# A change to a kernel

A Trainium2 kernel in raw Bass. Each change is traced through the code before it is run; then its result is given, and at the end why.

## The inputs

The reference program's inputs, by name, type and shape:

~~~text
L0_attn_hidden_states: float32 [1, 2048, 256]
L0_attn_in_proj_w: float32 [256, 8512]
L0_attn_conv_w: float32 [4352, 4]
L0_attn_conv_b: float32 [4352]
L0_attn_dt_bias: float32 [64]
L0_attn_A_log: float32 [64]
L0_attn_D_param: float32 [64]
L0_attn_norm_w: float32 [4096]
L0_attn_out_proj_w: float32 [4096, 256]
L0_ffn_lut: float32 [16]
L0_ffn_gate_idx: int32 [688, 256]
L0_ffn_up_idx: int32 [688, 256]
L0_ffn_down_idx: int32 [256, 688]
~~~

## The kernel

This version passes the check below. Parts that the changes do not touch are left out, as marked.

~~~python
from contextlib import ExitStack
import concourse.bass as bass
from concourse import mybir
F32 = mybir.dt.float32
F32R = mybir.dt.float32r
I32 = mybir.dt.int32
ALU = mybir.AluOpType
ACT = mybir.ActivationFunctionType
P = 128
L = 2048
D = 256
KT = D // P
INTER = 688
MT = -(-INTER // P)
LUT = 16
H, HP, N = 64, 64, 128
DI = H * HP
TT = 512
NT = L // TT
CH = P
NC = L // CH
CPT = TT // CH
PAIRS = H // 2
TAPS = 4
EPS = 1e-5
def split_matmul(nc, out, l_hi, l_lo, r_hi, r_lo, start, stop, skip=False):
    nc.tensor.matmul(out, l_hi, r_hi, start=start, stop=False, skip_group_check=skip)
    nc.tensor.matmul(out, l_hi, r_lo, start=False, stop=False, skip_group_check=skip)
    return nc.tensor.matmul(out, l_lo, r_hi, start=False, stop=stop, skip_group_check=skip)
class LayerNorm:
# ... lines 31 to 38 left out
        self.step = sem(name + "_vector_step")
# ... lines 40 to 46 left out
    def chain(self, dve, ins):
        self.steps += 1
        ins.then_inc(self.step, 1)
        dve.wait_ge(self.step, self.steps)
    def stats_of(self, s):
        self.nc.vector.bn_stats(self.stats[:, s, :], self.x[:, s, :]).then_inc(self.step, 1)
        self.steps += 1
    def vector_stats(self, dve):
        nc = self.nc
        dve.wait_ge(self.step, self.steps)
        for s in range(NC):
            last = nc.vector.bn_aggr(self.mv[:, s, :], self.stats[:, s, :])
        self.chain(dve, last)
        nc.vector.tensor_scalar(self.ve[:], self.mv[:, :, 1], EPS, None, ALU.add).then_inc(self.var_ready, 1)
    def vector_normalise(self, dve):
        rsqrt_from_sqrt(self.nc, dve, self.sd, self.ve, self.rstd, self.t, self.sd_ready, self.chain)
        for s in range(NC):
            self.nc.vector.tensor_scalar(self.xn[:, s, :], self.x[:, s, :], self.mv[:, s, 0:1],
                                         self.rstd[:, s:s + 1], ALU.subtract, ALU.mult).then_inc(self.norm_done, 1)
    def scalar_sqrt(self, act):
        act.wait_ge(self.var_ready, 1)
        self.nc.scalar.activation(self.sd[:], self.ve[:], ACT.Sqrt).then_inc(self.sd_ready, 1)
    def tensor_transpose(self, pe):
        nc, rings = self.nc, len(self.banks)
        for g in range(NT):
            if g >= rings:
                pe.wait_ge(self.lo_done, KT * (g - rings + 1))
            for s in range(CPT * g, CPT * g + CPT):
                pe.wait_ge(self.norm_done, s + 1)
                for kt in range(KT):
                    c = (s % CPT) * P
                    last = nc.tensor.transpose(self.banks[g % rings][kt][:, c:c + P],
                                               self.xn[:, s, kt * P:(kt + 1) * P], self.ident[:])
            last.then_inc(self.transposed, 1)
    def scalar_hi(self, act):
        for g in range(NT):
            act.wait_ge(self.transposed, g + 1)
            for kt in range(KT):
                self.nc.scalar.activation(self.hi[:, kt, g * TT:(g + 1) * TT],
                                          self.banks[g % len(self.banks)][kt], ACT.Copy).then_inc(self.hi_done, 1)
    def vector_lo(self, dve):
        for g in range(NT):
            for kt in range(KT):
                dve.wait_ge(self.hi_done, KT * g + kt + 1)
                self.nc.vector.tensor_tensor(self.lo[:, kt, g * TT:(g + 1) * TT],
                                             self.banks[g % len(self.banks)][kt],
                                             self.hi[:, kt, g * TT:(g + 1) * TT].bitcast(F32),
                                             ALU.subtract).then_inc(self.lo_done, 1)
def rsqrt_from_sqrt(nc, dve, sd, ve, rstd, t, sd_ready, chain):
    dve.wait_ge(sd_ready, 1)
    chain(dve, nc.vector.reciprocal(rstd[:], sd[:]))
    chain(dve, nc.vector.tensor_tensor(t[:], rstd[:], rstd[:], ALU.mult))
    chain(dve, nc.vector.tensor_tensor(t[:], t[:], ve[:], ALU.mult))
    chain(dve, nc.vector.tensor_scalar(t[:], t[:], -0.5, 1.5, ALU.mult, ALU.add))
    chain(dve, nc.vector.tensor_tensor(rstd[:], rstd[:], t[:], ALU.mult))
class Ffn:
# ... lines 103 to 123 left out
        def down(T, m):
            pe.wait_ge(self.lo_done, T * MT + m + 2)
            if m == 0:
                pe.wait_ge(self.x_done, T + 1)
            for s in range(CPT):
                out = self.down[s // 2][:, (s % 2) * D:(s % 2 + 1) * D]
                last = split_matmul(nc, out, self.hh[:, m, s * P:(s + 1) * P], self.hl[:, m, s * P:(s + 1) * P],
                                    self.w["down_hi"][:, m, :], self.w["down_lo"][:, m, :],
                                    start=(m == 0 and s % 2 == 0), stop=(m == MT - 1), skip=True)
            last.then_inc(self.slot_free, 1)
            return last
# ... lines 135 to 152 left out
        def hi(T, m):
            act.wait_ge(self.h_done, T * MT + m + 3)
            act.wait_ge(self.slot_free, T * MT + m + 1)
            nc.scalar.activation(self.hh[:, m, :], self.h[:, m % 3, :], ACT.Copy).then_inc(self.hi_done, 1)
# ... lines 157 to 164 left out
    def vector(self, dve):
        nc = self.nc
        dve.sem_inc(self.h_done, 2)
        def lo(T, m):
            dve.wait_ge(self.hi_done, T * MT + m + 1)
            nc.vector.tensor_tensor(self.hl[:, m, :], self.h[:, m % 3, :], self.hh[:, m, :].bitcast(F32),
                                    ALU.subtract).then_inc(self.lo_done, 1)
        with dve.Fori(0, NT) as T:
            for m in range(MT):
                dve.wait_ge(self.silu_done, T * MT + m + 3)
                dve.wait_ge(self.up_done, T * MT + m + 1)
                dve.wait_ge(self.lo_done, T * MT + max(m - 2, 0) + 1)
                nc.vector.tensor_tensor(self.h[:, m % 3, :], self.up[m % 2], self.sg[:, m % 2, :],
                                        ALU.mult).then_inc(self.h_done, 1)
                if m >= 1:
                    lo(T, m - 1)
# ... lines 181 to 186 left out
            last.then_inc(self.x_done, 1)
    def pool(self, pool):
        pool.sem_inc(self.slot_free, MT)
        pool.sem_inc(self.lo_done, 1)
        pool.sem_inc(self.x_done, 1)
def macaron(nc, x, w_in, conv_w, conv_b, dt_bias, a_log, d_param, norm_w, w_out, lut, gate_idx, up_idx, down_idx, out):
# ... lines 193 to 195 left out
    X_COL, B_COL, DT_COL = DI, 2 * DI, 2 * DI + 2 * N
    ctx = ExitStack()
    sem = lambda name: ctx.enter_context(nc.semaphore(name))
    def scope():
        stack = ExitStack()
        return stack, (lambda name, shape, dt: stack.enter_context(nc.sbuf_tensor(name, shape, dt)))
    x1_dram = nc.dram_tensor("x1_scratch", (P, NC, D), F32, kind="Internal").ap()
    cum_dram = nc.dram_tensor("cum_scratch", (H, L), F32, kind="Internal").ap()
    e_dram = nc.dram_tensor("e_scratch", (H, L), F32, kind="Internal").ap()
    ffn_w_shapes = {"gate": [P, KT, MT * P], "up": [P, KT, MT * P], "down": [P, MT, D]}
    w_dram = {n + part: nc.dram_tensor(n + part + "_scratch", tuple(shape), F32, kind="Internal").ap()
              for n, shape in ffn_w_shapes.items() for part in ("_hi", "_lo")}
    psum = ctx.enter_context(nc.psum_tensor("psum", [P, 8, TT], F32))
# ... lines 209 to 215 left out
    PART = NC * 2
    CUM, DT, TO_END, CHUNK_DECAY = range(0, 4 * PART, PART)
    D_AT, NORM_AT, CONV_AT = 4 * PART, 4 * PART + 1, 4 * PART + 2
    BIAS_AT = CONV_AT + TAPS
    HEAD = 1
    ROW = HEAD + BIAS_AT + 1
    table_dram = nc.dram_tensor("table_scratch", (P, PAIRS, ROW), F32, kind="Internal").ap()
    st, sb = scope()
# ... lines 224 to 245 left out
    ORDER = ("gate", "up", "down")
    dec_bank = {"gate": 0, "up": 3, "down": 0}
    def dec_psum(n):
        return psum[:, dec_bank[n]:dec_bank[n] + 3, :].rearrange("p b c -> p (b c)")
    with nc.Block() as block:
        @block.sync
        def _(sp):
# ... lines 253 to 261 left out
            for i, n in enumerate(ORDER):
                sp.wait_ge(w_hi_done, i + 1)
                sp.wait_ge(w_lo_done, i + 1)
                for part in ("_hi", "_lo"):
                    sp.dma_start(w_dram[n + part], w[n + part][:].bitcast(F32)).then_inc(spilled, 16)
            sp.wait_ge(ffn1.x_done, NT + 1)
            sp.dma_start(x1_dram, x_res[:]).then_inc(spilled, 16)
            sp.wait_ge(spilled, 16 * (2 * len(ORDER) + 1))
        @block.gpsimd
        def _(pool):
            nc.gpsimd.memset(idx["gate"][:, MT - 1, :], -1).then_inc(pad_done, 1)
            nc.gpsimd.memset(idx["up"][:, MT - 1, :], -1).then_inc(pad_done, 1)
            nc.gpsimd.memset(idx["down"][:, :, INTER:], -1).then_inc(pad_done, 1)
            nc.gpsimd.memset(ident[:], 0.0).then_inc(const_done, 1)
            nc.gpsimd.memset(upper[:], 1.0).then_inc(const_done, 1)
            nc.gpsimd.memset(ones[:], 1.0).then_inc(const_done, 1)
            pool.wait_ge(const_done, 3)
            nc.gpsimd.affine_select(out=ident[:], in_=ident[:], compare_op=ALU.not_equal, fill=1.0, base=0,
                                    pattern=[[-1, P]], channel_multiplier=1).then_inc(const_done, 1)
# ... lines 281 to 298 left out
        def _(dve):
# ... lines 300 to 306 left out
            def pick(i, n):
                dve.wait_ge(idx_in[n], 32 if n != "down" else 16)
                for k in range(LUT):
                    step = i * LUT + k
                    if step >= 2:
                        dve.wait_ge(picked_used, step - 1)
                    nc.vector.tensor_scalar(picked[:, step % 2, :], idx[n][:].rearrange("p a b -> p (a b)"), float(k),
                                            lut_sb[:, k:k + 1], ALU.is_equal, ALU.mult).then_inc(picked_done, 1)
            def weights_lo(i, n):
                dve.wait_ge(w_hi_done, i + 1)
                nc.vector.tensor_tensor(w[n + "_lo"][:].rearrange("p a b -> p (a b)"), dec_psum(n),
                                        w[n + "_hi"][:].rearrange("p a b -> p (a b)").bitcast(F32),
                                        ALU.subtract).then_inc(w_lo_done, 1)
# ... lines 320 to 326 left out
            ffn1.vector(dve)
            dve.wait_ge(ffn1.x_done, NT + 1)
            for s in range(NC):
                ln2.stats_of(s)
# ... lines 331 to 334 left out
        def _(pe):
            pe.wait_ge(const_done, 5)
            ln1.tensor_transpose(pe)
            for i, n in enumerate(ORDER):
# ... lines 339 to 341 left out
                for k in range(LUT):
                    step = i * LUT + k
                    pe.wait_ge(picked_done, step + 1)
                    for c in range(cols):
                        for r in range(rows):
# ... lines 347 to 357 left out
    acc_scope, sb = scope()
    mixed = sb("mixed", [P, KT, L], F32)
    squares = sb("squares", [P, L], F32)
    shared_scope, sb = scope()
    CT = sb("CT", [P, L], F32)
    B_tok = sb("B_tok", [P, NC, N], F32)
    CB = sb("CB", [P, NC, CH], F32)
    st, sb = scope()
# ... lines 366 to 400 left out
    def part(at):
        return table[:, :, HEAD + at:HEAD + at + PART].rearrange("p k (c h) -> p c k h", h=2)
    by_pair = lambda t: t.rearrange("p c (k h) -> p c k h", h=2)
    two_banks = lambda b: psum[:, b:b + 2, :].rearrange("p b (c h) -> p (b c) h", h=H)
    with nc.Block() as block:
        @block.sync
        def _(sp):
# ... lines 408 to 411 left out
            with nc.allow_non_contiguous_dma(reason="small per-channel vectors"):
# ... lines 413 to 418 left out
                for half in range(2):
                    sp.dma_start(table[half * HP:(half + 1) * HP, :, HEAD + D_AT],
                                 d_pairs[half].partition_broadcast(HP)).then_inc(chan_in, 16)
            sp.wait_ge(cumT_done, 2 * NT)
            sp.dma_start(cum_dram, cumT[:]).then_inc(cum_out, 16)
            sp.dma_start(e_dram, eT[:]).then_inc(cum_out, 16)
# ... lines 425 to 428 left out
            sp.wait_ge(cum_out, 48)
        @block.gpsimd
        def _(pool):
            nc.gpsimd.memset(raw[:, :, 0:TAPS - 1], 0.0).then_inc(raw_pad, 1)
            nc.gpsimd.memset(table[:, :, 0], 0.0).then_inc(dt_stored, 1)
            nc.gpsimd.memset(squares[:], 0.0)
            nc.gpsimd.memset(mixed[:], 0.0)
        @block.scalar
        def _(act):
# ... lines 438 to 443 left out
            nc.scalar.activation(ez[:], ez[:], ACT.Exp).then_inc(ez_ready, 1)
            for g in range(2 * NT):
                act.wait_ge(bc_proj, g + 1)
                bc, t = divmod(g, NT)
                nc.scalar.activation(raw[:, bc, TAPS - 1 + t * TT:TAPS - 1 + (t + 1) * TT], bank(g % 4),
                                     ACT.Copy).then_inc(bc_evac, 1)
            act.wait_ge(ez1_ready, 1)
# ... lines 451 to 455 left out
            nc.scalar.activation(part(TO_END), by_pair(end_arg[:]), ACT.Exp).then_inc(decays_done, 1)
            act.wait_ge(bc_step, 2 * TAPS)
            nc.scalar.activation(conv[:, 0, :], conv[:, 0, :], ACT.Silu).then_inc(bc_ready, 1)
            nc.scalar.activation(CT[:], conv[:, 1, :], ACT.Silu).then_inc(bc_ready, 1)
            for g in range(NT):
                act.wait_ge(B_turned, g + 1)
                nc.scalar.activation(B_tok[:, g * CPT:(g + 1) * CPT, :],
                                     bank(g).rearrange("p (c n) -> p c n", n=N), ACT.Copy).then_inc(B_tok_done, 1)
            for g in range(NT):
                act.wait_ge(cum_turned, g + 1)
                nc.scalar.activation(cumT[:, g * TT:(g + 1) * TT], psum[0:H, 4 + g, :], ACT.Copy).then_inc(cumT_done, 1)
                nc.scalar.activation(eT[:, g * TT:(g + 1) * TT], psum[0:H, 4 + g, :], ACT.Exp).then_inc(cumT_done, 1)
        @block.vector
        def _(dve):
            steps = [0]
            def chain(ins):
                steps[0] += 1
                ins.then_inc(prep_step, 1)
                dve.wait_ge(prep_step, steps[0])
# ... lines 475 to 478 left out
            dve.wait_ge(vec_in, 32)
            chain(nc.vector.tensor_tensor(z[:], two_banks(4), dt_bias_sb[:].unsqueeze(1).to_broadcast([P, NC, H]), ALU.add))
            chain(nc.vector.tensor_scalar(zmax[:], z[:], 0.0, None, ALU.max))
            nc.vector.scalar_tensor_tensor(ez[:], zmax[:], -2.0, z[:], ALU.mult, ALU.add).then_inc(na_ready, 1)
            dve.wait_ge(ez_ready, 1)
            nc.vector.tensor_scalar(ez1[:], ez[:], 1.0, None, ALU.add).then_inc(ez1_ready, 1)
            dve.wait_ge(ez1_ready, 1)
            chain(nc.vector.scalar_tensor_tensor(z[:], ez1[:], -1.0, ez[:], ALU.add, ALU.subtract))
            chain(nc.vector.tensor_tensor(zmax[:], zmax[:], z[:], ALU.subtract))
            dve.wait_ge(ln_ready, 1)
            chain(nc.vector.tensor_tensor(dt[:], lnz[:], zmax[:], ALU.add))
            dve.wait_ge(a_ready, 1)
            nc.vector.scalar_tensor_tensor(dA[:], dt[:], -1.0, a_exp[:].unsqueeze(1).to_broadcast([P, NC, H]),
                                           ALU.mult, ALU.mult).then_inc(dA_ready, 1)
            nc.vector.tensor_copy(part(DT), by_pair(dt[:])).then_inc(dt_stored, 1)
            dve.wait_ge(raw_pad, 1)
            dve.wait_ge(conv_in, 32)
            dve.wait_ge(bc_evac, 2 * NT)
            for tap in range(TAPS):
                for bc in range(2):
                    if tap == 0:
                        ins = nc.vector.tensor_scalar(conv[:, bc, :], raw[:, bc, 0:L], conv_bc[:, bc, 0:1],
                                                      bias_bc[:, bc:bc + 1], ALU.mult, ALU.add)
                    else:
                        dve.wait_ge(bc_step, 2 * (tap - 1) + bc + 1)
                        ins = nc.vector.scalar_tensor_tensor(conv[:, bc, :], raw[:, bc, tap:tap + L],
                                                             conv_bc[:, bc, tap:tap + 1], conv[:, bc, :],
                                                             ALU.mult, ALU.add)
                    ins.then_inc(bc_step, 1)
                if tap == 1:
                    dve.wait_ge(cum_psum, 1)
                    nc.vector.tensor_copy(cum[:], two_banks(6)).then_inc(cum_ready, 1)
                    dve.wait_ge(cum_ready, 1)
                    dve.wait_ge(total_psum, 1)
                    nc.vector.tensor_tensor(end_arg[:], two_banks(4), cum[:], ALU.subtract).then_inc(end_arg_ready, 1)
            for g in range(NT):
                dve.wait_ge(CB_psum, g + 1)
                nc.vector.tensor_tensor(CB[:, g * CPT:(g + 1) * CPT, :], bank(g).rearrange("p (c i) -> p c i", i=CH),
                                        upper[:].unsqueeze(1).to_broadcast([P, CPT, CH]), ALU.mult).then_inc(CB_done, 1)
        @block.tensor
        def _(pe):
# ... lines 520 to 525 left out
            last.then_inc(dt_proj, 1)
            for g in range(2 * NT):
                bc, t = divmod(g, NT)
                if g >= 4:
                    pe.wait_ge(bc_evac, g - 3)
                for kt in range(KT):
                    last = split_matmul(nc, bank(g % 4), w_bc_hi[:, kt, bc * N:(bc + 1) * N],
                                        w_bc_lo[:, kt, bc * N:(bc + 1) * N], xT_hi[:, kt, t * TT:(t + 1) * TT],
                                        xT_lo[:, kt, t * TT:(t + 1) * TT], start=(kt == 0), stop=(kt == KT - 1))
                last.then_inc(bc_proj, 1)
            pe.wait_ge(dA_ready, 1)
            half = NC // 2
            for b in range(2):
                last = nc.tensor.matmul(bank(6 + b), upper[:], dA[:, b * half:(b + 1) * half, :], start=True, stop=True)
            last.then_inc(cum_psum, 1)
            for b in range(2):
                last = nc.tensor.matmul(bank(4 + b), ones[:], dA[:, b * half:(b + 1) * half, :], start=True, stop=True)
            last.then_inc(total_psum, 1)
            pe.wait_ge(end_arg_ready, 1)
            pe.wait_ge(decays_done, 2)
            for g in range(NT):
                for c in range(CPT):
                    last = nc.tensor.transpose(psum[0:H, 4 + g, c * CH:(c + 1) * CH], cum[:, g * CPT + c, :], ident[:])
                last.then_inc(cum_turned, 1)
            pe.wait_ge(bc_ready, 2)
            for g in range(NT):
                for c in range(CPT):
                    tok = (g * CPT + c) * CH
                    last = nc.tensor.transpose(bank(g)[:, c * N:(c + 1) * N], conv[:, 0, tok:tok + CH], ident[:])
                last.then_inc(B_turned, 1)
            for g in range(NT):
                pe.wait_ge(B_tok_done, g + 1)
                for c in range(CPT):
                    tok = (g * CPT + c) * CH
                    last = nc.tensor.matmul(bank(g)[:, c * CH:(c + 1) * CH], conv[:, 0, tok:tok + CH],
                                            CT[:, tok:tok + CH], start=True, stop=True)
                last.then_inc(CB_psum, 1)
    st.close()
    st, sb = scope()
    GP = 4
    GROUPS = PAIRS // GP
    SLOTS = GP * NT
    xw_raw = sb("xw_raw", [P, 2, KT, P], F32)
    gw_raw = sb("gw_raw", [P, KT, GP * P], F32)
    xw_hi = sb("xw_hi", [P, KT, GP * P], F32R)
    xw_lo = sb("xw_lo", [P, KT, GP * P], F32R)
    gw_hi = sb("gw_hi", [P, KT, GP * P], F32R)
    gw_lo = sb("gw_lo", [P, KT, GP * P], F32R)
    wo_raw = sb("wo_raw", [P, 2, D], F32)
    wo = sb("wo", [P, GP, D], F32)
    halo = sb("halo", [P, 2, GP, TAPS - 1], F32)
    xs = sb("xs", [P, 8, TT], F32)
    sg = sb("sg", [P, 8, TT], F32)
    xdt = sb("xdt", [P, 4, CPT, 2, HP], F32)
    xend = sb("xend", [P, 2, CPT, 2, HP], F32)
    cum_row = sb("cum_row", [P, 2, 2, TT], F32)
    e_row = sb("e_row", [P, 2, TT], F32)
    M = sb("M", [P, 4, 2, TT], F32)
    carry = sb("carry", [P, 2, GP, 2, HP], F32)
    inner = sb("inner", [P, 2, CPT - 1, 2, HP], F32)
    zero_state = sb("zero_state", [P, 2, HP], F32)
    hid = sb("hid", [P, 2, TT], F32)
    sq = sb("sq", [P, TT], F32)
    row = sb("row", [P, 2, GP, NORM_AT], F32)
    conv_row = sb("conv_row", [P, 2, GP, ROW - HEAD - NORM_AT], F32)
    TAP_AT = 1
    names = ("zeroed x_proj x_evac conv_step conv_done xs_done g_proj g_evac sg_done x_turned xdt_done xend_done "
             "states_done scan_step off_done off_scaled relu_done exp_done M_done diag_done v_done hid_done sq_done squares_done "
             "out_done mixed_done xw_hi_done xw_lo_done gw_in gw_hi_done gw_lo_done wo_done")
    (zeroed, x_proj, x_evac, conv_step, conv_done, xs_done, g_proj, g_evac, sg_done, x_turned, xdt_done, xend_done,
     states_done, scan_step, off_done, off_scaled, relu_done, exp_done, M_done, diag_done, v_done, hid_done, sq_done, squares_done,
     out_done, mixed_done, xw_hi_done, xw_lo_done, gw_in, gw_hi_done, gw_lo_done, wo_done) = [
        sem("loop_" + n) for n in names.split()]
    cum_in, e_in, xw_in, wo_in = [[sem(f"{n}{i}") for i in range(2)] for n in ("cum_in", "e_in", "xw_in", "wo_in")]
    row_in, conv_row_in = [[[sem(f"{n}{i}_{j}") for j in range(GP)] for i in range(2)] for n in ("row_in", "conv_row_in")]
    X_BANK, XT_BANK, ST_BANK, Y_BANK, G_BANK, OUT_BANK = 0, 2, 3, 4, 5, 6
    per_slot = [x_proj, x_evac, conv_done, xs_done, g_proj, g_evac, sg_done, x_turned, xdt_done, xend_done,
                states_done, off_done, off_scaled, relu_done, exp_done, M_done, diag_done, v_done, hid_done, sq_done, squares_done,
                out_done]
    AHEAD = 16
    TILES_AHEAD = 2
    def nth(G, v):
        return G * SLOTS + (v + 1 + AHEAD)
    def scans(G, v, c, h):
        g, u = divmod(v, SLOTS)
        return G * 120 + (g * 120 + 8 * u - 2 * max(u - 12, 0) + 2 * c + h + 1)
    def at_slot(v):
        return v % GP, v // GP % NT
    def tile(t):
        return slice(t * TT, (t + 1) * TT)
    def live(u, ahead, last):
        return u + ahead >= 0 and not (last and u + ahead >= SLOTS)
    def group_of(G, v):
        return G + v // SLOTS
    def loaded(G, v):
        return (group_of(G, v) // 2 + 1) * 16
    def per_chunk_head(G, at, v):
        j, t = at_slot(v)
        at += t * CPT * 2
        return (row[:, group_of(G, v) % 2, j, at:at + CPT * 2].rearrange("p (c h) -> p c h", h=2).unsqueeze(3)
                .to_broadcast([P, CPT, 2, HP]))
    def scalar_of(G, v, at, chunk=0, h=0):
        return row[:, group_of(G, v) % 2, v % GP, at + 2 * chunk + h:at + 2 * chunk + h + 1]
    def tap_of(G, v, tap):
        return conv_row[:, group_of(G, v) % 2, v % GP, TAP_AT + tap:TAP_AT + tap + 1]
    def run(eng, slot):
        for u in range(-8, 0):
            slot(0, u, False)
        for G in range(GROUPS):
            for u in range(SLOTS):
                slot(G, u, G == GROUPS - 1)
    with nc.Block() as block:
        @block.sync
        def _(sp):
            def at(value):
                return value if isinstance(value, int) else sp.snap(value)
            def load_x_weights(G, j):
                col = at(G * (GP * P) + X_COL + j * P)
                if j >= 2:
                    sp.wait_ge(xw_lo_done, G * GP + j - 1)
                elif not (isinstance(G, int) and G == 0):
                    sp.wait_ge(xw_lo_done, G * GP + j - 1)
                sp.dma_start(xw_raw[:, j % 2], w_in_t[:, :, bass.ds(col, P)]).then_inc(xw_in[j % 2], 16)
            def load_g_weights(G):
                half = GP * P // 2
                col = [at(G * (GP * P) + h * half) for h in range(2)]
                if not (isinstance(G, int) and G == 0):
                    sp.wait_ge(gw_lo_done, G * 2)
                for h in (1, 0):
                    sp.dma_start(gw_raw[:, :, h * half:(h + 1) * half],
                                 w_in_t[:, :, bass.ds(col[h], half)]).then_inc(gw_in, 16)
            def load_wo(G, j):
                r = at(G * (GP * P) + j * P)
                if j >= 2 or not (isinstance(G, int) and G == 0):
                    sp.wait_ge(wo_done, G * GP + j - 1)
                sp.dma_start(wo_raw[:, j % 2], w_out[bass.ds(r, P), :]).then_inc(wo_in[j % 2], 16)
            def load_row(G, j):
                pair = G * GP + j
                if G >= 2:
                    sp.wait_ge(v_done, nth(G - 1, j - GP))
                sp.dma_start(row[:, G % 2, j, :], table_dram[:, pair:pair + 1, HEAD:HEAD + NORM_AT]
                             .rearrange("p o r -> p (o r)")).then_inc(row_in[G % 2][j], 16)
            def load_conv_row(G, j):
                pair = G * GP + j
                if G >= 2:
                    sp.wait_ge(conv_done, nth(G - 1, j - GP))
                sp.dma_start(conv_row[:, G % 2, j, :], table_dram[:, pair:pair + 1, HEAD + NORM_AT:ROW]
                             .rearrange("p o r -> p (o r)")).then_inc(conv_row_in[G % 2][j], 16)
            def load_cum(G, v):
                j, t = at_slot(v)
                head = [at(G * (2 * GP) + (v // SLOTS * GP + j) * 2 + h) for h in range(2)]
                sp.wait_ge(relu_done, nth(G, v - 2))
                for h in range(2):
                    sp.dma_start(cum_row[:, v % 2, h, :],
                                 cum_dram[bass.ds(head[h], 1), tile(t)].partition_broadcast(P)
                                 .rearrange("p o t -> p (o t)")).then_inc(cum_in[v % 2], 16)
            def load_e(G, v):
                j, t = at_slot(v)
                head = [at(G * (2 * GP) + (v // SLOTS * GP + j) * 2 + h) for h in range(2)]
                sp.wait_ge(off_scaled, nth(G, v - 2))
                for h in range(2):
                    sp.dma_start(e_row[h * HP:(h + 1) * HP, v % 2, :],
                                 e_dram[bass.ds(head[h], 1), tile(t)].partition_broadcast(HP)
                                 .rearrange("p o t -> p (o t)")).then_inc(e_in[v % 2], 16)
# ... lines 690 to 702 left out
            def slot(G, u, last):
                if live(u, 5, last):
                    load_cum(G, u + 5)
                if live(u, 4, last):
                    load_e(G, u + 4)
                if u < 0 or last:
                    return
                if u in (2, 3):
                    load_x_weights(G + 1, u - 2)
                if u == 4:
                    load_g_weights(G + 1)
                if u in (7, 8):
                    load_x_weights(G + 1, u - 5)
                if u < GP:
                    load_conv_row(G + 1, u)
                    load_row(G + 1, u)
                if u in (10, 11):
                    load_wo(G + 1, u - 10)
                if u in (13, 14):
                    load_wo(G + 1, u - 11)
            run(sp, slot)
        @block.scalar
        def _(act):
            def split_x_hi(G, j):
                act.wait_ge(xw_in[j % 2], G * 32 + (j // 2 + 1) * 16)
                act.wait_ge(x_proj, nth(G, j - GP))
                nc.scalar.activation(xw_hi[:, :, j * P:(j + 1) * P], xw_raw[:, j % 2], ACT.Copy).then_inc(xw_hi_done, 1)
            def split_g_hi(G, half):
                cols = slice(half * 2 * P, (half + 1) * 2 * P)
                act.wait_ge(gw_in, G * 32 + 32)
                act.wait_ge(g_proj, nth(G, 2 * half + 1 - GP))
                nc.scalar.activation(gw_hi[:, :, cols], gw_raw[:, :, cols], ACT.Copy).then_inc(gw_hi_done, 1)
            def square(G, v):
                act.wait_ge(hid_done, nth(G, v))
                act.wait_ge(squares_done, nth(G, v - 1))
                nc.scalar.activation(sq[:], hid[:, v % 2, :], ACT.Square).then_inc(sq_done, 1)
            def silu_x(G, v):
                act.wait_ge(conv_done, nth(G, v))
                nc.scalar.activation(xs[:, v % 8, :], xs[:, v % 8, :], ACT.Silu).then_inc(xs_done, 1)
            def evac_g(G, v):
                act.wait_ge(g_proj, nth(G, v))
                act.wait_ge(hid_done, nth(G, v - 8))
                nc.scalar.activation(sg[:, v % 8, :], bank(G_BANK), ACT.Copy).then_inc(g_evac, 1)
            def silu_g(G, v):
                act.wait_ge(g_evac, nth(G, v))
                nc.scalar.activation(sg[:, v % 8, :], sg[:, v % 8, :], ACT.Silu).then_inc(sg_done, 1)
            def relus(G, v):
                j, t = at_slot(v)
                act.wait_ge(cum_in[v % 2], G * (16 * SLOTS) + (v // 2 + 1) * 32)
                act.wait_ge(row_in[group_of(G, v) % 2][j], loaded(G, v))
                act.wait_ge(diag_done, nth(G, v - 4))
                for h in range(2):
                    for c in range(CPT):
                        last = nc.scalar.activation(M[:, v % 4, h, c * CH:(c + 1) * CH],
                                                    cum_row[:, v % 2, h, c * CH:(c + 1) * CH], ACT.Relu,
                                                    bias=scalar_of(G, v, CUM, t * CPT + c, h), scale=-1.0)
                last.then_inc(relu_done, 1)
            def decays(G, v):
                act.wait_ge(relu_done, nth(G, v))
                nc.scalar.activation(M[:, v % 4], M[:, v % 4], ACT.Exp, scale=-1.0).then_inc(exp_done, 1)
            def evac_x(G, v):
                j, t = at_slot(v)
                act.wait_ge(x_proj, nth(G, v))
                act.wait_ge(conv_row_in[group_of(G, v) % 2][j], loaded(G, v))
                act.wait_ge(v_done, nth(G, v - 8))
                nc.scalar.activation(xs[:, v % 8, :], bank(X_BANK + v % 2), ACT.Identity, bias=tap_of(G, v, TAPS),
                                     scale=tap_of(G, v, TAPS - 1)).then_inc(x_evac, 1)
            act.wait_ge(zeroed, 1)
            for j in range(GP):
                split_x_hi(0, j)
            for half in range(2):
                split_g_hi(0, half)
            def slot(G, u, last):
                if live(u, 0, last):
                    square(G, u)
                phase = u % GP == 0 and live(u, 4, last)
                if phase:
                    for v in range(u + 4, u + 8):
                        silu_g(G, v)
                    for v in range(u + 4, u + 7):
                        silu_x(G, v)
                elif live(u, 3, last):
                    relus(G, u + 3)
                if live(u, 8, last):
                    evac_g(G, u + 8)
                    evac_x(G, u + 8)
                if phase:
                    silu_x(G, u + 7)
                    if live(u, 3, last):
                        relus(G, u + 3)
                if live(u, 3, last):
                    decays(G, u + 3)
                if u >= 0 and not last:
                    if u in (6, 8):
                        split_g_hi(G + 1, u // 2 - 3)
                    if 6 <= u < 6 + GP:
                        split_x_hi(G + 1, u - 6)
            run(act, slot)
        @block.gpsimd
        def _(pool):
            for s in per_slot:
                pool.sem_inc(s, AHEAD)
            pool.sem_inc(mixed_done, TILES_AHEAD)
            nc.gpsimd.memset(zero_state[:], 0.0).then_inc(zeroed, 1)
            def split_x_lo(G, j):
                pool.wait_ge(xw_hi_done, G * GP + j + 1)
                nc.gpsimd.tensor_tensor(xw_lo[:, :, j * P:(j + 1) * P], xw_raw[:, j % 2],
                                        xw_hi[:, :, j * P:(j + 1) * P].bitcast(F32), ALU.subtract).then_inc(xw_lo_done, 1)
            def split_g_lo(G, half):
                cols = slice(half * 2 * P, (half + 1) * 2 * P)
                pool.wait_ge(gw_hi_done, G * 2 + half + 1)
                nc.gpsimd.tensor_tensor(gw_lo[:, :, cols], gw_raw[:, :, cols], gw_hi[:, :, cols].bitcast(F32),
                                        ALU.subtract).then_inc(gw_lo_done, 1)
            def add_squares(G, v):
                j, t = at_slot(v)
                pool.wait_ge(sq_done, nth(G, v))
                nc.gpsimd.tensor_tensor(squares[:, tile(t)], squares[:, tile(t)], sq[:], ALU.add).then_inc(squares_done, 1)
            def to_chunk_end(G, v):
                pool.wait_ge(xdt_done, nth(G, v))
                pool.wait_ge(states_done, nth(G, v - 2))
                nc.gpsimd.tensor_tensor(xend[:, v % 2], xdt[:, v % 4], per_chunk_head(G, TO_END, v),
                                        ALU.mult).then_inc(xend_done, 1)
            def gate(G, v):
                pool.wait_ge(v_done, nth(G, v))
                pool.wait_ge(sg_done, nth(G, v))
                nc.gpsimd.tensor_tensor(hid[:, v % 2, :], hid[:, v % 2, :], sg[:, v % 8, :], ALU.mult).then_inc(hid_done, 1)
            for j in range(GP):
                split_x_lo(0, j)
            for half in range(2):
                split_g_lo(0, half)
            def slot(G, u, last):
                if live(u, 0, last):
                    add_squares(G, u)
                if live(u, 3, last):
                    to_chunk_end(G, u + 3)
                if live(u, 1, last):
                    gate(G, u + 1)
                if u >= 0 and not last:
                    if u in (6, 8):
                        split_g_lo(G + 1, u // 2 - 3)
                    if 6 <= u < 6 + GP:
                        split_x_lo(G + 1, u - 6)
            run(pool, slot)
        @block.vector
        def _(dve):
            def conv_tap(G, v, step):
                j, t = at_slot(v)
                tap = TAPS - 2 - step
                shift = TAPS - 1 - tap
                if step == 0:
                    dve.wait_ge(x_evac, nth(G, v))
                    dve.wait_ge(conv_done, nth(G, v - 4))
                else:
                    dve.wait_ge(conv_step, G * (2 * SLOTS) + (2 * v + step))
                if t > 0:
                    nc.vector.scalar_tensor_tensor(xs[:, v % 8, 0:shift], halo[:, t % 2, j, TAPS - 1 - shift:], tap_of(G, v, tap),
                                                   xs[:, v % 8, 0:shift], ALU.mult, ALU.add)
                if tap == 0 and t < NT - 1:
                    nc.vector.tensor_copy(halo[:, (t + 1) % 2, j, :], psum[:, X_BANK + v % 2, TT - TAPS + 1:TT])
                nc.vector.scalar_tensor_tensor(xs[:, v % 8, shift:], psum[:, X_BANK + v % 2, 0:TT - shift], tap_of(G, v, tap),
                                               xs[:, v % 8, shift:], ALU.mult, ALU.add).then_inc(
                                                   conv_done if tap == 0 else conv_step, 1)
            def times_dt(G, v):
                j, t = at_slot(v)
                dve.wait_ge(x_turned, nth(G, v))
                dve.wait_ge(row_in[group_of(G, v) % 2][j], loaded(G, v))
                dve.wait_ge(diag_done, nth(G, v - 4))
                dve.wait_ge(xend_done, nth(G, v - 4))
                nc.vector.tensor_tensor(xdt[:, v % 4], psum[:, XT_BANK, :].rearrange("p (c h q) -> p c h q", h=2, q=HP),
                                        per_chunk_head(G, DT, v), ALU.mult).then_inc(xdt_done, 1)
            def masked(G, v):
                j, t = at_slot(v)
                dve.wait_ge(exp_done, nth(G, v))
                cb = CB[:, t * CPT:(t + 1) * CPT, :].rearrange("p c i -> p (c i)").unsqueeze(1).to_broadcast([P, 2, TT])
                nc.vector.tensor_tensor(M[:, v % 4], M[:, v % 4], cb, ALU.mult).then_inc(M_done, 1)
            def scan(G, v, c):
                j, t = at_slot(v)
                if c == 0:
                    dve.wait_ge(states_done, nth(G, v))
                    dve.wait_ge(off_done, nth(G, v - 2))
                chunk = t * CPT + c
                if chunk == NC - 1:
                    return
                for h in range(2):
                    if c > 0:
                        dve.wait_ge(scan_step, scans(G, v, c - 1, h))
                        before = inner[:, v % 2, c - 1, h, :]
                    else:
                        before = zero_state[:, h, :] if t == 0 else carry[:, t % 2, j, h, :]
                    after = carry[:, (t + 1) % 2, j, h, :] if c == CPT - 1 else inner[:, v % 2, c, h, :]
                    nc.vector.scalar_tensor_tensor(after, before, scalar_of(G, v, CHUNK_DECAY, chunk, h),
                                                   psum[:, ST_BANK, c * P + h * HP:c * P + (h + 1) * HP],
                                                   ALU.mult, ALU.add).then_inc(scan_step, 1)
            def scale_off(G, v):
                dve.wait_ge(off_done, nth(G, v))
                dve.wait_ge(e_in[v % 2], G * (16 * SLOTS) + (v // 2 + 1) * 32)
                nc.vector.tensor_tensor(psum[:, Y_BANK, :], psum[:, Y_BANK, :], e_row[:, v % 2, :],
                                        ALU.mult).then_inc(off_scaled, 1)
            def skip_path(G, v):
                j, t = at_slot(v)
                dve.wait_ge(diag_done, nth(G, v))
                dve.wait_ge(out_done, nth(G, v - 2))
                dve.wait_ge(sq_done, nth(G, v - 2))
                nc.vector.scalar_tensor_tensor(hid[:, v % 2, :], xs[:, v % 8, :], scalar_of(G, v, D_AT),
                                               psum[:, Y_BANK, :], ALU.mult, ALU.add).then_inc(v_done, 1)
            def add_out(G, v):
                j, t = at_slot(v)
                dve.wait_ge(out_done, nth(G, v))
                for m in range(KT):
                    nc.vector.tensor_tensor(mixed[:, m, tile(t)], psum[:, OUT_BANK + m, :], mixed[:, m, tile(t)],
                                            ALU.add).then_inc(mixed_done, 1)
            def wo_scale(G, j):
                dve.wait_ge(wo_in[j % 2], G * 32 + (j // 2 + 1) * 16)
                dve.wait_ge(conv_row_in[G % 2][j], loaded(G, 0))
                dve.wait_ge(out_done, nth(G, j - GP))
                nc.vector.tensor_scalar(wo[:, j, :], wo_raw[:, j % 2, :], conv_row[:, G % 2, j, 0:1], None,
                                        ALU.mult).then_inc(wo_done, 1)
            dve.wait_ge(zeroed, 1)
            for j in range(GP):
                wo_scale(0, j)
            def slot(G, u, last):
                if live(u, 7, last):
                    conv_tap(G, u + 7, 0)
                if live(u, 2, last):
                    scan(G, u + 2, 0)
                if live(u, 7, last):
                    conv_tap(G, u + 7, 1)
                if live(u, 2, last):
                    scan(G, u + 2, 1)
                if live(u, 7, last):
                    conv_tap(G, u + 7, 2)
                if live(u, 2, last):
                    scan(G, u + 2, 2)
                if live(u, 3, last):
                    times_dt(G, u + 3)
                if live(u, 2, last):
                    scan(G, u + 2, 3)
                if live(u, 1, last):
                    skip_path(G, u + 1)
                if live(u, 2, last):
                    masked(G, u + 2)
                    scale_off(G, u + 2)
                if u >= 0:
                    if u % GP == GP - 1:
                        add_out(G, u)
                    if u >= 12 and not last:
                        wo_scale(G + 1, u - 12)
            run(dve, slot)
        @block.tensor
        def _(pe):
            def proj(G, v, out, hi, lo, done):
                j, t = at_slot(v)
                for kt in range(KT):
                    last = split_matmul(nc, out, hi[:, kt, j * P:(j + 1) * P],
                                        lo[:, kt, j * P:(j + 1) * P], xT_hi[:, kt, tile(t)], xT_lo[:, kt, tile(t)],
                                        start=(kt == 0), stop=(kt == KT - 1))
                last.then_inc(done, 1)
            def proj_x(G, v):
                j = v % GP
                pe.wait_ge(xw_lo_done, G * GP + (v // SLOTS * GP + j + 1))
                pe.wait_ge(conv_done, nth(G, v - 2))
                proj(G, v, bank(X_BANK + v % 2), xw_hi, xw_lo, x_proj)
            def proj_g(G, v):
                j = v % GP
                pe.wait_ge(gw_lo_done, G * 2 + (v // SLOTS * 2 + j // 2 + 1))
                pe.wait_ge(g_evac, nth(G, v - 1))
                proj(G, v, bank(G_BANK), gw_hi, gw_lo, g_proj)
            def turn_x(G, v):
                pe.wait_ge(xs_done, nth(G, v))
                pe.wait_ge(xdt_done, nth(G, v - 1))
                for c in range(CPT):
                    last = nc.tensor.transpose(psum[:, XT_BANK, c * P:(c + 1) * P], xs[:, v % 8, c * CH:(c + 1) * CH], ident[:])
                last.then_inc(x_turned, 1)
            def states(G, v):
                j, t = at_slot(v)
                pe.wait_ge(xend_done, nth(G, v))
                if not (isinstance(G, int) and v == 0):
                    pe.wait_ge(scan_step, scans(G, v, 0, 0) - 1)
                for c in range(CPT):
                    last = nc.tensor.matmul(psum[:, ST_BANK, c * P:(c + 1) * P], B_tok[:, t * CPT + c, :],
                                            xend[:, v % 2, c].rearrange("p h q -> p (h q)"), start=True, stop=True)
                last.then_inc(states_done, 1)
            def off(G, v):
                j, t = at_slot(v)
                pe.wait_ge(scan_step, scans(G, v, 2, 1))
                pe.wait_ge(v_done, nth(G, v - 1))
                for c in range(CPT):
                    if c > 0:
                        before = inner[:, v % 2, c - 1]
                    else:
                        before = zero_state[:] if t == 0 else carry[:, t % 2, j]
                    tok = (t * CPT + c) * CH
                    last = nc.tensor.matmul(psum[:, Y_BANK, c * CH:(c + 1) * CH],
                                            before.rearrange("p h q -> p (h q)"), CT[:, tok:tok + CH],
                                            start=(c == 0), stop=False, skip_group_check=True)
                last.then_inc(off_done, 1)
            def diag(G, v):
                pe.wait_ge(M_done, nth(G, v))
                pe.wait_ge(off_scaled, nth(G, v))
                for c in range(CPT):
                    for h in range(2):
                        last = nc.tensor.matmul(psum[h * HP:(h + 1) * HP, Y_BANK, c * CH:(c + 1) * CH],
                                                xdt[:, v % 4, c, h, :], M[:, v % 4, h, c * CH:(c + 1) * CH],
                                                start=False, stop=True, skip_group_check=True)
                last.then_inc(diag_done, 1)
            def out_proj(G, v):
                j, t = at_slot(v)
                pe.wait_ge(hid_done, nth(G, v))
                pe.wait_ge(wo_done, G * GP + j + 1)
                if j == 0:
                    pe.wait_ge(mixed_done, G * (2 * NT) + 2 * t + TILES_AHEAD)
                for m in range(KT):
                    last = nc.tensor.matmul(psum[:, OUT_BANK + m, :], wo[:, j, m * P:(m + 1) * P], hid[:, v % 2, :],
                                            start=(j == 0), stop=(j == GP - 1))
                last.then_inc(out_done, 1)
            pe.wait_ge(zeroed, 1)
            def slot(G, u, last):
                if live(u, 2, last):
                    states(G, u + 2)
                if live(u, 3, last):
                    turn_x(G, u + 3)
                if live(u, 1, last):
                    diag(G, u + 1)
                if live(u, 8, last):
                    proj_g(G, u + 8)
                    proj_x(G, u + 8)
                if live(u, 0, last):
                    out_proj(G, u)
                if live(u, 2, last):
                    off(G, u + 2)
# ... lines 1033 to 1035 left out
    st, sb = scope()
# ... lines 1037 to 1049 left out
    with nc.Block() as block:
        @block.sync
        def _(sp):
            sp.dma_start(x_res[:], x1_dram).then_inc(x1_in, 16)
            for n in ORDER:
                for part in ("_hi", "_lo"):
                    sp.dma_start(w[n + part][:].bitcast(F32), w_dram[n + part]).then_inc(w_back, 16)
            for T in range(NT):
                sp.wait_ge(ffn2.x_done, T + 2)
                sp.dma_start(out_rows[:, T * CPT:(T + 1) * CPT, :],
                             x_res[:, T * CPT:(T + 1) * CPT, :]).then_inc(rows_out, 16)
            sp.wait_ge(rows_out, 16 * NT)
        @block.gpsimd
        def _(pool):
            ffn2.pool(pool)
        @block.scalar
        def _(act):
            act.wait_ge(rms_var, 1)
            nc.scalar.activation(rms_sd[:], rms_ve[:], ACT.Sqrt).then_inc(rms_sd_ready, 1)
            ln3.scalar_sqrt(act)
            ln3.scalar_hi(act)
            ffn2.scalar(act)
        @block.vector
        def _(dve):
            steps = [0]
            def chain(dve, ins):
                steps[0] += 1
                ins.then_inc(rms_step, 1)
                dve.wait_ge(rms_step, steps[0])
            dve.wait_ge(sums_psum, 1)
            nc.vector.tensor_scalar(rms_ve[:], bank(0)[:, 0:NC], 1.0 / DI, EPS, ALU.mult, ALU.add).then_inc(rms_var, 1)
            rsqrt_from_sqrt(nc, dve, rms_sd, rms_ve, rms, rms_t, rms_sd_ready, chain)
            dve.wait_ge(x1_in, 16)
            for s in range(NC):
                dve.wait_ge(mixed_turned, s + 1)
                nc.vector.scalar_tensor_tensor(x_res[:, s, :], bank(1 + s % 3)[:, 0:D], rms[:, s:s + 1], x_res[:, s, :],
                                               ALU.mult, ALU.add).then_inc(x2_done, 1)
                if s >= 1:
                    dve.wait_ge(x2_done, s)
# ... lines 1089 to 1114 left out
INPUTS = ["L0_attn_hidden_states", "L0_attn_in_proj_w", "L0_attn_conv_w", "L0_attn_conv_b", "L0_attn_dt_bias",
          "L0_attn_A_log", "L0_attn_D_param", "L0_attn_norm_w", "L0_attn_out_proj_w", "L0_ffn_lut",
          "L0_ffn_gate_idx", "L0_ffn_up_idx", "L0_ffn_down_idx"]
def kernel(**inputs):
# ... lines 1119 to 1123 left out
    for name in INPUTS:
        a = np.ascontiguousarray(inputs[name])
        arrays[name + "_dram"] = a
        args.append(nc.dram_tensor(name + "_dram", a.shape, mybir.dt.from_np(a.dtype), kind="ExternalInput").ap())
    out = nc.dram_tensor("out_dram", (1, L, D), F32, kind="ExternalOutput").ap()
# ... lines 1129 to 1132 left out
~~~

## The check

Each version is built for the chip and then run in the instruction-level simulator with its race detector on. The run must end, and the outputs must be finite and agree with the reference within bounds. A version can fail by a data race, a semaphore race, a deadlock, NaN or inf, wrong values, a read of memory that it has not written, or a refusal by the build. The simulator fills memory that was never written with NaN and refuses most reads of bytes that still belong to an earlier tile.

## Change 1, to the kernel above

~~~diff
--- before.py
+++ after.py
@@ -574,6 +574,7 @@
     wo_raw = sb("wo_raw", [P, 2, D], F32)
     wo = sb("wo", [P, GP, D], F32)
     halo = sb("halo", [P, 2, GP, TAPS - 1], F32)
+    halo_sum = sb("halo_sum", [P, 4, TAPS - 1], F32)
     xs = sb("xs", [P, 8, TT], F32)
     sg = sb("sg", [P, 8, TT], F32)
     xdt = sb("xdt", [P, 4, CPT, 2, HP], F32)
@@ -597,6 +598,7 @@
      out_done, mixed_done, xw_hi_done, xw_lo_done, gw_in, gw_hi_done, gw_lo_done, wo_done) = [
         sem("loop_" + n) for n in names.split()]
     cum_in, e_in, xw_in, wo_in = [[sem(f"{n}{i}") for i in range(2)] for n in ("cum_in", "e_in", "xw_in", "wo_in")]
+    halo_in, halo_step, halo_done = sem("halo_in"), sem("halo_step"), sem("halo_done")
     row_in, conv_row_in = [[[sem(f"{n}{i}_{j}") for j in range(GP)] for i in range(2)] for n in ("row_in", "conv_row_in")]
     X_BANK, XT_BANK, ST_BANK, Y_BANK, G_BANK, OUT_BANK = 0, 2, 3, 4, 5, 6
     per_slot = [x_proj, x_evac, conv_done, xs_done, g_proj, g_evac, sg_done, x_turned, xdt_done, xend_done,
@@ -609,6 +611,12 @@
     def scans(G, v, c, h):
         g, u = divmod(v, SLOTS)
         return G * 120 + (g * 120 + 8 * u - 2 * max(u - 12, 0) + 2 * c + h + 1)
+    def inner_tiles(G, v):
+        g, u = divmod(v, SLOTS)
+        return (G + g) * (SLOTS - GP) + min(u + 1, SLOTS - GP)
+    def later_tiles(G, v):
+        g, u = divmod(v, SLOTS)
+        return (G + g) * (SLOTS - GP) + max(u + 1 - GP, 0)
     def at_slot(v):
         return v % GP, v // GP % NT
     def tile(t):
@@ -813,6 +821,22 @@
                 pool.wait_ge(gw_hi_done, G * 2 + half + 1)
                 nc.gpsimd.tensor_tensor(gw_lo[:, :, cols], gw_raw[:, :, cols], gw_hi[:, :, cols].bitcast(F32),
                                         ALU.subtract).then_inc(gw_lo_done, 1)
+            def sum_halo(G, v):
+                j, t = at_slot(v)
+                if t == 0:
+                    return
+                n = 2 * (later_tiles(G, v) - 1)
+                pool.wait_ge(halo_in, inner_tiles(G, v - GP))
+                pool.wait_ge(conv_done, nth(G, v - 4))
+                pool.wait_ge(conv_row_in[group_of(G, v) % 2][j], loaded(G, v))
+                nc.gpsimd.tensor_scalar(halo_sum[:, v % 4, :], halo[:, t % 2, j, :], tap_of(G, v, 0), None,
+                                        ALU.mult).then_inc(halo_step, 1)
+                for tap in range(1, TAPS - 1):
+                    shift = TAPS - 1 - tap
+                    pool.wait_ge(halo_step, n + tap)
+                    nc.gpsimd.scalar_tensor_tensor(halo_sum[:, v % 4, 0:shift], halo[:, t % 2, j, tap:], tap_of(G, v, tap),
+                                                   halo_sum[:, v % 4, 0:shift], ALU.mult, ALU.add).then_inc(
+                                                       halo_done if shift == 1 else halo_step, 1)
             def add_squares(G, v):
                 j, t = at_slot(v)
                 pool.wait_ge(sq_done, nth(G, v))
@@ -833,6 +857,8 @@
             def slot(G, u, last):
                 if live(u, 0, last):
                     add_squares(G, u)
+                if live(u, 10, last):
+                    sum_halo(G, u + 10)
                 if live(u, 3, last):
                     to_chunk_end(G, u + 3)
                 if live(u, 1, last):
@@ -854,11 +880,12 @@
                     dve.wait_ge(conv_done, nth(G, v - 4))
                 else:
                     dve.wait_ge(conv_step, G * (2 * SLOTS) + (2 * v + step))
-                if t > 0:
-                    nc.vector.scalar_tensor_tensor(xs[:, v % 8, 0:shift], halo[:, t % 2, j, TAPS - 1 - shift:], tap_of(G, v, tap),
-                                                   xs[:, v % 8, 0:shift], ALU.mult, ALU.add)
-                if tap == 0 and t < NT - 1:
-                    nc.vector.tensor_copy(halo[:, (t + 1) % 2, j, :], psum[:, X_BANK + v % 2, TT - TAPS + 1:TT])
+                if step == 0 and t < NT - 1:
+                    nc.vector.tensor_copy(halo[:, (t + 1) % 2, j, :],
+                                          psum[:, X_BANK + v % 2, TT - TAPS + 1:TT]).then_inc(halo_in, 1)
+                if tap == 0 and t > 0:
+                    dve.wait_ge(halo_done, later_tiles(G, v))
+                    nc.vector.tensor_tensor(xs[:, v % 8, 0:shift], halo_sum[:, v % 4, :], xs[:, v % 8, 0:shift], ALU.add)
                 nc.vector.scalar_tensor_tensor(xs[:, v % 8, shift:], psum[:, X_BANK + v % 2, 0:TT - shift], tap_of(G, v, tap),
                                                xs[:, v % 8, shift:], ALU.mult, ALU.add).then_inc(
                                                    conv_done if tap == 0 else conv_step, 1)
~~~

### Trace

1. Hunks in order.
- Allocation: `halo_sum`, [P, 4, 3] F32, 48 bytes per partition.
- Semaphores: `halo_in`, `halo_step`, `halo_done`.
- Helpers: `inner_tiles` and `later_tiles` count tiles with t < 3 and t > 0.
- Pool: `sum_halo(G, v)` reads `halo`, `conv_row`; writes `halo_sum`; waits on `halo_in`, `conv_done`, `conv_row_in`, `halo_step`.
- Pool slot: calls `sum_halo(G, u + 10)` between `add_squares` and `to_chunk_end`.
- Vector `conv_tap`: the halo copy moves from step 2 to step 0 and increments `halo_in`. Three small halo operations become one `tensor_tensor` at step 2 behind `halo_done`.

2. Arithmetic. TAPS = 4, so steps 0, 1, 2 have taps 2, 1, 0 and shifts 1, 2, 3. The removed code added `halo[3-shift:]` times the tap into `xs[0:shift]`. The new sum writes `halo_sum[0:3] = halo[0:3] * tap0`. It then adds `halo[1:] * tap1` into columns 0 to 1 and `halo[2:] * tap2` into column 0. Lengths are 3, 2, 1 on both sides. The added operation at tap 0 covers `xs[0:3]`, since shift is 3. The terms are identical, and only the fp32 addition order changes.

3. Are all inputs of the step 2 addition ready? Column 1 of `xs` is also written by step 0's large operation, and column 2 by steps 0 and 1. Step 2 waits `conv_step` at 2v + 2 in group 0; each tile increments it at steps 0 and 1, so v = 4 waits for 10, which is step 1 of tile 4. The `x_evac` write was waited for at step 0. The large step 2 operation writes `xs[3:]`, disjoint from the small one. `silu_x` waits on `conv_done`, incremented by the large operation behind the small one. The Trainium skill states that the Vector queue is strict FIFO, and the per-operation DRAIN keeps the next operation from starting until the pipe empties; its warning concerns a consumer starting too soon, whereas here the consumer waits for a still later completion.

4. Counts of `halo_in`. It rises once per tile with t < 3, twelve per group. Tile 4 waits `inner_tiles(0, 0)` = 1, tile 9 waits `inner_tiles(0, 5)` = 6, tile 15 waits `inner_tiles(0, 11)` = 12. Called as (0, 20), the argument 16 gives g = 1, u = 0, hence 13, the first copy of group 1. In group 7, tile 15 waits 7*12 + 12 = 96, the final total.

5. Counts of `halo_step` and `halo_done`. Shift 1 occurs only at tap 2, so each later tile gives two `halo_step` increments and one `halo_done`. Tile 4: `later_tiles` = 1, n = 0, waits 1 and 2. Tile 15: 12, n = 22, waits 23 and 24. Tile 20 called from group 0: 13, n = 24, waits 25 and 26. The Vector engine asks for `later_tiles(1, 4)` = 13, the same value. Every increment of each semaphore comes from one engine.
The three Pool operations wait on each other's completion, so `halo_done` implies that all three have landed, including on different Q7 cores.

6. Is any later tile skipped by the lookahead? Pool slots begin at u = -8, so the first call is v = 2. Tiles 0 to 3 have t = 0 and return anyway; tile 4 is handled at u = -6. In group 7 the last live call is u = 5, v = 15. Between groups, u = 6 to 9 gives v = 16 to 19, t = 0, and u = 10 gives v = 20. All 12 later tiles per group occur once.

7. Can the moved copy overwrite halo columns still being read by Pool? Tile v writes parity (t+1)%2, which for t = 2 `sum_halo(v-4)` read at tile t-1. Vector passed `halo_done` for v-4 at its step 2 before reaching v. Example: tile 8 (t = 2) writes parity 1, read by the sum of tile 4 (t = 1); `halo_done` at 1 precedes it. Across groups, tile 16 writes parity 1, last read for tile 12, covered by the wait at 9. Tile 0 writes parity 1 with no prior reader.
The forward direction is closed by `halo_in`.

8. PSUM source of the copy. At step 0, `x_evac` at nth(v) follows `x_proj`, and the Scalar read of that bank is complete. `proj_x` rewrites the bank only after `conv_done` of v-2, while `conv_done` of v follows the copy. So tile v's bank is stable through steps 0 to 2.

9. Reuse of `halo_sum`. Slot v%4 was read by Vector for tile v-4; `pool.wait_ge(conv_done, nth(G, v - 4))` covers that read, because the incrementing operation follows it in the FIFO. For v = 8 the wait is 4 + 17 = 21, tile 4 finished. The next read waits on `halo_done`.

10. `conv_row` from Pool. The read waits on `conv_row_in[...]` at `loaded`: group 0 and 1 at 16, group 2 at 32. Overwrite for G+2 waits `conv_done` of group G's tile 12+j. That tile's completion passed through `halo_done`, so all Pool reads for that j are finished. Tile 20's row is requested at slot 0, well before Pool slot 10. The initial loads lie in omitted lines, though `evac_x` depends on the same semaphores at the same values.

11. Could the lookahead of 10 deadlock? In slot u Pool waits for `conv_done` of u+6, issued by Vector in slot u-1. That needs PE and Scalar slot u-2, and `halo_done` of u+6, issued by Pool in slot u-4. The scans mixed into Vector slot u-1 need `states_done(u+1)`, hence `xend_done(u+1)` from Pool slot u-2. No chain returns to Pool slot u. In steady state `to_chunk_end(u+3)` in the same slot already waits for Vector slot u, a later point.
Prologue: u = -6 waits for tile 0, convolved in Vector slot -7 from PE and Scalar slot -8; the needed group 0 splits precede `run`. Around u = 6 to 9 the weight splits follow calls that return at once. At u = 10, tile 20 waits for tile 16, whose `split_x_lo` ran in Pool slot 6 and whose projection is in PE slot 8.

12. Build rules. All new Pool operands are SBUF F32 with 128 partitions; the PSUM copy stays on Vector. The scalars are [P, 1] slices. Pool `scalar_tensor_tensor` is a form not printed elsewhere in this kernel, and the Trainium skill does not say whether the builder takes it on Pool; this remains a small uncertainty. The two SBUF inputs of the new Vector addition start in the same quadrant. Growth is 48 bytes and three semaphores; full totals cannot be formed because allocations are left out.

13. Forecast: a pass. The riskiest new access is Pool's read of `halo` against Vector's next copy into the same parity, closed by `dve.wait_ge(halo_done, later_tiles(G, v))` at the earlier tile. Reuse of `halo_sum` is closed by the `conv_done` wait four tiles back. The remaining doubt is refusal of the Pool instruction form.

Verdict before the run: it passes the check (chance of passing: 85 in 100).

### Result

The version was refused by the build.

~~~text
ValueError: I-6539: Engine Pool is invalid for TensorScalarPtr instruction. Must be DVE. A scalar_tensor_tensor runs only on the Vector engine (DVE), and the compiler refuses the program. Use nc.vector.scalar_tensor_tensor
  line 871, in _: run(pool, slot)
  line 641, in run: slot(0, u, False)
  line 861, in slot: sum_halo(G, u + 10)
  line 837, in sum_halo: nc.gpsimd.scalar_tensor_tensor(halo_sum[:, v % 4, 0:shift], halo[:, t % 2, j, tap:], tap_of(G, v, tap),
~~~

## Trying a fix

Step 12 raised this doubt: I-6539 refuses `nc.gpsimd.scalar_tensor_tensor` at line 837 because Pool cannot run it. The `tensor_scalar` before it was accepted. A repair keeps the sum on Pool with `tensor_scalar` and `tensor_tensor`, and supplies product storage, waits, and a recounted `halo_step`. No other Pool line printed uses the form.

~~~diff
--- before.py
+++ after.py
@@ -576,4 +576,5 @@
     halo = sb("halo", [P, 2, GP, TAPS - 1], F32)
     halo_sum = sb("halo_sum", [P, 4, TAPS - 1], F32)
+    halo_term = sb("halo_term", [P, 4, TAPS - 2], F32)
     xs = sb("xs", [P, 8, TT], F32)
     sg = sb("sg", [P, 8, TT], F32)
@@ -826,5 +827,5 @@
                 if t == 0:
                     return
-                n = 2 * (later_tiles(G, v) - 1)
+                n = 4 * (later_tiles(G, v) - 1)
                 pool.wait_ge(halo_in, inner_tiles(G, v - GP))
                 pool.wait_ge(conv_done, nth(G, v - 4))
@@ -834,8 +835,11 @@
                 for tap in range(1, TAPS - 1):
                     shift = TAPS - 1 - tap
-                    pool.wait_ge(halo_step, n + tap)
-                    nc.gpsimd.scalar_tensor_tensor(halo_sum[:, v % 4, 0:shift], halo[:, t % 2, j, tap:], tap_of(G, v, tap),
-                                                   halo_sum[:, v % 4, 0:shift], ALU.mult, ALU.add).then_inc(
-                                                       halo_done if shift == 1 else halo_step, 1)
+                    pool.wait_ge(halo_step, n + 2 * tap - 1)
+                    nc.gpsimd.tensor_scalar(halo_term[:, v % 4, 0:shift], halo[:, t % 2, j, tap:], tap_of(G, v, tap), None,
+                                            ALU.mult).then_inc(halo_step, 1)
+                    pool.wait_ge(halo_step, n + 2 * tap)
+                    nc.gpsimd.tensor_tensor(halo_sum[:, v % 4, 0:shift], halo_sum[:, v % 4, 0:shift],
+                                            halo_term[:, v % 4, 0:shift], ALU.add).then_inc(
+                                                halo_done if shift == 1 else halo_step, 1)
             def add_squares(G, v):
                 j, t = at_slot(v)
~~~

Each later tile now makes four `halo_step` increments, then one `halo_done`; tile 4 waits for 1, 2, 3, 4 and tile 5 starts at n = 4. The `conv_done` wait four tiles back follows `halo_done`, so it also guards reuse of `halo_term`. The new risks are 32 more bytes per partition, whose total rests on left-out allocations, and a synchronisation fault that the refusal hid. Both operation kinds have already built on Pool, so a pass is likely. Chance of passing: 85 in 100.

The patched version passed the check.

The pass confirms that the build takes `tensor_scalar` and `tensor_tensor` on Pool here, that the 32 bytes fit, and that the checker finds no fault in the recounted waits; it was not run on a chip. The patch cures the fault. It gives up the fused multiply-add, for two more Pool operations per later tile. Before this run `tensor_scalar` had only been accepted as a call, so "already built" claimed slightly too much.

## Why change 1 failed

The deciding rule comes from the build: `scalar_tensor_tensor` belongs to the Vector engine alone. Before the change, every printed use of the form was on `nc.vector`, which protected these lines. The first call of `sum_halo` that does not return early is for tile 4, at u = -6, and the builder stops in it at tap = 1. No operand value, semaphore count or order matters.

On a chip. The build refuses this version, so no program exists and nothing reaches a chip.

The trace in hindsight. Step 12 noticed "a form not printed elsewhere in this kernel" on Pool and kept it as "a small uncertainty", and step 13 still forecast a pass. The doubt was the right one and was weighed too lightly.

The printed code gave a strong hint, not proof. Before the change every printed `scalar_tensor_tensor` is on `nc.vector`, while the printed Pool compute uses only `memset`, `affine_select` and `tensor_tensor`. Knowledge of the builder's rule settles the case before any count.

Step 3 leaned on the DRAIN for order. The Trainium skill's page "VectorE: DVE Perf Modes" says that the DRAIN is no data-visibility fence, so it could not carry that point. The two writes of step 2 touch disjoint columns of `xs`, and the kernel before the change, which passes, already issues a small `xs` write with no increment just before the large one with no wait between them.

The counts in steps 4 to 6 hold on recount for the failing version. Step 5 names a call that does not occur: Vector reaches that tile at u = 13 of group 0 as `later_tiles(0, 20)`, not as `later_tiles(1, 4)`, and the value 13 is the same. The patched version keeps the lookahead and the `halo_in` and `halo_done` counts, and it passed; it replaces the `halo_step` counts of step 5.

To carry over. When a change moves Vector work to Pool, check each instruction form against the engines that accept it before tracing semaphores. A `scalar_tensor_tensor` on `nc.gpsimd` is refused by the build, and a multiply-add there whose addend is a tensor can be made of a `tensor_scalar` multiply and a `tensor_tensor` add, with the semaphore counts redone.
